# A change to a kernel

A Trainium2 kernel in raw Bass. Each change is traced through the code before it is run; then its result is given, and at the end why.

## The inputs

The reference program's inputs, by name, type and shape:

~~~text
x: float32 [128, 64, 128]
ctx_1024: float32 [128, 64, 128]
mask_1x1xSxS2_if1: int32 [1, 1, 64, 64]
mask_BxS2_if1: int32 [128, 64]
g_xattn: float32 [4]
g_ffn: float32 [4]
L0_xattn_Wq: float32 [128, 128]
L0_xattn_Wk: float32 [128, 128]
L0_xattn_Wv: float32 [128, 128]
L0_xattn_Wp: float32 [128, 128]
L0_xattn_bp: float32 [128]
L0_ffn_ln_gamma: float32 [128]
L0_ffn_ln_beta: float32 [128]
L0_ffn_router_w: float32 [8, 128]
L0_ffn_gate_up_w: float32 [8, 768, 128]
L0_ffn_down_w: float32 [8, 128, 384]
L0_ffn_shared_gate_up_w: float32 [256, 128]
L0_ffn_shared_down_w: float32 [128, 128]
L1_xattn_Wq: float32 [128, 128]
L1_xattn_bq: float32 [128]
L1_xattn_Wk: float32 [128, 128]
L1_xattn_bk: float32 [128]
L1_xattn_Wv: float32 [128, 128]
L1_xattn_bv: float32 [128]
L1_xattn_Wo: float32 [128, 128]
L1_xattn_bo: float32 [128]
L1_ffn_gate_w: float32 [8, 128]
L1_ffn_gate_b: float32 [8]
L1_ffn_rms_w: float32 [8]
L1_ffn_w1: float32 [8, 128, 256]
L1_ffn_b1: float32 [8, 256]
L1_ffn_w2: float32 [8, 256, 128]
L1_ffn_b2: float32 [8, 128]
L2_xattn_w_q: float32 [128, 128]
L2_xattn_w_k: float32 [128, 128]
L2_xattn_w_v: float32 [128, 128]
L2_xattn_w_o: float32 [128, 128]
L2_ffn_weight: float32 [128, 128]
L2_ffn_bias: float32 [128]
L3_xattn_Wq: float32 [16, 128, 8]
L3_xattn_bq: float32 [16, 8]
L3_xattn_Wk: float32 [16, 128, 8]
L3_xattn_bk: float32 [16, 8]
L3_xattn_Wv: float32 [16, 128, 8]
L3_xattn_bv: float32 [16, 8]
L3_xattn_Wo: float32 [128, 128]
L3_xattn_bo: float32 [128]
L3_ffn_router_w: float32 [8, 128]
L3_ffn_w1: float32 [8, 512, 128]
L3_ffn_b1: float32 [8, 512]
L3_ffn_w2: float32 [8, 128, 512]
L3_ffn_b2: float32 [8, 128]
~~~

## The kernel

This version passes the check below. Parts that the changes do not touch are left out, as marked.

~~~python
from contextlib import ExitStack
import numpy as np
import concourse.bass as bass
from concourse import mybir
F32 = mybir.dt.float32
F16 = mybir.dt.float16
BF16 = mybir.dt.bfloat16
F8 = mybir.dt.float8e4
I32 = mybir.dt.int32
ALU = mybir.AluOpType
ACT = mybir.ActivationFunctionType
AX = mybir.AxisListType.X
P = 128
BATCH, SEQ, D = 128, 64, 128
# ... lines 15 to 17 left out
LT = 4
CW = LT * P
CHUNKS = TILES // LT
NP = CHUNKS + 1
# ... lines 22 to 29 left out
GROUPS = {1: [2 * E]}
K0 = 4
N_CONST = 19
N_INIT = 17
# ... lines 34 to 41 stand in the diff
SLOT = 256
NB = 2 * TOK // SLOT + E
XROWS = E * (REGION + SLOT)
YROWS = 2 * TOK + 2 * E * SLOT
# ... lines 46 to 50 left out
def program(nc, a, out):
    xg = nc.dram_tensor("xg", (XROWS, XW), F32, kind="Internal").ap()
    yg = nc.dram_tensor("yg", (YROWS, D), F32, kind="Internal").ap()
    with ExitStack() as ctx:
# ... lines 55 to 59 left out
        def sem(name):
            sems[name] = ctx.enter_context(nc.semaphore(name))
            return sems[name]
        x_sb = sb("x_sb", [P, (TILES + LT) * D])
        work = sb("work", [P, 4096])
        sc = work[:, 0:2048].rearrange("p (b h k) -> p b h k", b=2, h=H)
        pT = work[:, 2048:4096].rearrange("p (b n) -> p b n", b=2)
        hbuf = work[:, 0:2560].rearrange("p (b n) -> p b n", b=5)
# ... lines 68 to 78 stand in the diff
        ctxT = sb("ctxT", [P, 2, CW])
        w_att = sb("w_att", [P, 6, D])
        xn = sb("xn", [P, LT, D])
        xT = sb("xT", [P, 2, CW])
        qT = sb("qT", [P, 2, CW])
        kT = sb("kT", [P, CW])
# ... lines 85 to 88 left out
        gbo = sb("gbo", [P, D])
# ... lines 90 to 92 left out
        ident = sb("ident", [P, P])
# ... lines 94 to 100 left out
        tg = sb("tg", [P, 8])
        st = sb("st", [P, LT, 6])
        mv = sb("mv", [P, LT, 2])
        ve = sb("ve", [P, LT])
        rstd = sb("rstd", [P, LT])
        mhalf = sb("mhalf", [P, LT])
        eps = sb("eps", [P, LT])
# ... lines 108 to 135 left out
        mst = sb("mst", [P, GT, 6])
        mmv = sb("mmv", [P, GT, 2])
        mrstd = sb("mrstd", [P, 2, GT])
# ... lines 139 to 156 left out
        wq16 = sb("wq16", [P, D], BF16)
        bias2 = sb("bias2", [P, D])
# ... lines 159 to 161 left out
        psY = psum("psY", 512)
        psX = psum("psX", 512)
# ... lines 164 to 167 left out
        const_in, x_in, kexp_in = map(sem, ("const_in", "x_in", "kexp_in"))
        ctx_in = [sem("ctx_in0"), sem("ctx_in1")]
        watt_in, wffn_in, mask_in, out_done, x_rest = map(sem, ("watt_in", "wffn_in", "mask_in", "out_done", "x_rest"))
        init, setup, wq_ok, phase_done = map(sem, ("init", "setup", "wq_ok", "phase_done"))
        ln_mv, ln_eps, ln_rstd, ln_xn = map(sem, ("ln_mv", "ln_eps", "ln_rstd", "ln_xn"))
        xt_ps, xt_sb = map(sem, ("xt_ps", "xt_sb"))
        q_ps, q_ev, rope1, kt_ok, v_ok = map(sem, ("q_ps", "q_ev", "rope1", "kt_ok", "v_ok"))
        s_ps, s_max, s_sub, p_ok, t_ps, pt_ok, pv_ps, rd_ok, at_sb = map(
            sem, ("s_ps", "s_max", "s_sub", "p_ok", "t_ps", "pt_ok", "pv_ps", "rd_ok", "at_sb"))
        s_go, ln_d = map(sem, ("s_go", "ln_d"))
        bv_ok, gb_ps, gb_ok, x_b, y_ps, x_up = map(sem, ("bv_ok", "gb_ps", "gb_ok", "x_b", "y_ps", "x_up"))
        m_ok, b2_ps, b2_ok = map(sem, ("m_ok", "b2_ps", "b2_ok"))
        x_g = sem("x_g")
        FF = {}
        for n in (1,):
            FF[n] = {k: sem(f"{k}{n}") for k in ("up_ps", "act_ok", "dn_ps", "g_done", "r_ps", "r_seq", "r_act", "r_exp")}
# ... lines 184 to 204 stand in the diff
            return per * u + plus if i is None else i * (2 * per) + (per * u + plus)
        def barrier(e, n):
            e.drain().then_inc(phase_done, 1)
            e.wait_ge(phase_done, 5 * (n + 1))
        def xs(i, u, t, n=1):
            if i is None:
                return x_sb[:, (u * LT + t) * D:(u * LT + t + n) * D]
            return x_sb[:, bass.ds(i * (2 * CW) + (u * LT + t) * D, n * D)]
# ... lines 213 to 222 left out
        def ahead(u, s, by):
            return u + (s + by) // LT, (s + by) % LT
        def v3(ap, n):
            return ap.rearrange("p (a b) -> p a b", a=n)
        block = ctx.enter_context(nc.Block())
        @block.sync
        def _(sp):
# ... lines 230 to 253 left out
            def attention(lay):
# ... lines 255 to 274 left out
                def masks(i, u):
                    at = slice(u * LT, u * LT + LT) if i is None else bass.ds(sp.snap(i * (2 * LT) + u * LT), LT)
                    sp.wait_ge(m_ok, val(i, u, 1, 1))
                    for b in range(2):
                        src = a["mask_bk"][:, b, at, :]
                        sp.dma_start(m_int[:, b, :, :], src.broadcast_to([P, LT, SEQ])).then_inc(mask_in, 16)
# ... lines 281 to 305 left out
                def turn(i, u):
                    ctx_load(i, u + 3)
                    if lay == 1 and u + 3 < CHUNKS:
                        y_load(i, u + 3)
                    if lay == 2:
                        masks(i, u + 2)
                    spread_k(i, u + 2)
# ... lines 313 to 325 left out
            def experts(lay):
                m = MO[lay]
                sp.wait_ge(m["tab"], 1)
                for x in range(E):
                    row = sp.value_load(padrow[0:1, x:x + 1], min_val=0, max_val=XROWS - SLOT)
# ... lines 331 to 337 left out
                def rows_in(j):
# ... lines 339 to 342 left out
                    row = sp.value_load(table[0:1, j, 0:1], min_val=0, max_val=XROWS - SLOT)
                    sp.dma_start(xin[:, b, :, :], xg[bass.ds(row, SLOT), :].rearrange("(t p) d -> p t d", p=P))                        .then_inc(m[f"xl{b}"], 16)
                for j in range(NB):
                    rows_in(j)
            def results_in():
                m = MO[3]
                for u in range(CHUNKS):
                    if u >= 4:
                        sp.wait_ge(m["c_ok"], u - 3)
                    sp.dma_start(yfin[u % 4], yg[u * 2 * CW:(u + 1) * 2 * CW, :].rearrange("(t p c) d -> p t c d", p=P, c=2))\
                        .then_inc(m[f"yi{u % 4}"], 16)
            attention(0)
            barrier(sp, 0)
            barrier(sp, 1)
            experts(0)
            barrier(sp, 2)
            attention(1)
            barrier(sp, 3)
# ... lines 361 to 371 stand in the diff
            e = pool
            for s in CREDITED:
                e.sem_inc(s, K0)
# ... lines 375 to 397 left out
            def ln(ph, i, u):
                n = val(i, u, 1, ph * NP + 1)
                e.wait_ge(ln_mv, n)
                e.tensor_tensor(ve[:, :], mv[:, :, 1], eps[:, :], ALU.add).then_inc(ln_eps, 1)
                e.wait_ge(ln_eps, n)
                e.tensor_tensor(rstd[:, :], ve[:, :], mhalf[:, :], ALU.pow).then_inc(ln_rstd, 1)
# ... lines 404 to 440 left out
            def attention(lay):
# ... lines 442 to 453 left out
                def turn(i, u):
# ... lines 455 to 463 left out
                turn(None, 0)
                turn(None, 1)
                with e.Fori(0, (CHUNKS - 4) // 2) as i:
                    turn(i, 2)
# ... lines 468 to 473 stand in the diff
                    b = (c % 2) * LT
                    e.wait_ge(m["mv"], c + 1)
                    e.tensor_scalar(mrstd[:, 0, b:b + LT], mmv[:, b:b + LT, 1], EPS, None, ALU.add).then_inc(m["ve"], 1)
                    e.wait_ge(m["ve"], c + 1)
                    e.tensor_tensor(mrstd[:, 1, b:b + LT], mrstd[:, 0, b:b + LT],
                                    mhalf[:, 0:1].broadcast_to([P, LT]), ALU.pow).then_inc(m["rstd"], 1)
                def scatter(k):
                    g, c, t0 = k // 8, k // 4 % 2, 2 * (k % 4)
                    if k % 8 == 0:
                        e.wait_ge(m["seq"], MSTEPS[lay] * (g + 1))
                    for t in range(t0, t0 + 2):
                        e.indirect_dma_start(
                            out=xg, out_offset=bass.IndirectOffsetOnAxis(ap=posi[:, g, c, t:t + 1], axis=0),
                            in_=ring[g % 4][:, t, :], in_offset=None, bounds_check=XROWS - 1)\
                            .then_inc(m[f"sd{g % 4}"], 16)
# ... lines 489 to 513 left out
            def dispatch(lay):
# ... lines 515 to 517 left out
                def norm(g):
# ... lines 519 to 525 left out
                        e.tensor_scalar(mrstd[:, g % 2, :], mmv[:, :, 1], EPS, None, ALU.add).then_inc(m["ve"], 1)
# ... lines 527 to 548 left out
            def feed_forward(lay):
                ln(FFP[lay], None, 0)
                if lay == 1:
                    route1(None, 0)
                with e.Fori(0, CHUNKS // 2) as i:
                    for u in range(2):
                        ln(FFP[lay], i, u + 1)
                        if lay == 1:
                            route1(i, u + 1)
            def results_out(lay):
# ... lines 559 to 568 left out
            attention(0)
            barrier(e, 0)
            dispatch(0)
            barrier(e, 1)
            results_out(0)
            barrier(e, 2)
            attention(1)
# ... lines 576 to 589 stand in the diff
                e.tensor_tensor(y[:, :, 0, :], y[:, :, 0, :], y[:, :, 1, :], ALU.add).then_inc(MO[3]["y2"], 1)
        @block.scalar
        def _(act):
            e = act
# ... lines 594 to 596 left out
            e.activation(tg[:, :], tg[:, :], ACT.Tanh).then_inc(setup, 1)
            def xt(ph, i, u):
                n = val(i, u, 1, ph * NP + 1)
                e.wait_ge(xt_ps, n)
                if i is not None or u >= 2:
# ... lines 602 to 604 left out
                    else:
                        e.wait_ge(FF[1]["up_ps"], val(i, u - 1, sum(GROUPS[1]), K0))
                e.activation(xT[:, u % 2, :], psX[:, :], ACT.Copy).then_inc(xt_sb, 1)
# ... lines 608 to 612 left out
            def k_out(lay, i, u):
# ... lines 614 to 624 left out
            def v_out(lay, i, u):
# ... lines 626 to 640 left out
            def q_out(lay, i, u):
                if i is not None or u >= 2:
                    e.wait_ge(s_ps, val(i, u - 1, LT, K0 + lay * NS))
                kw = {} if lay in (0, 2) else {"bias": vec[:, (8 if lay == 1 else 9):(9 if lay == 1 else 10)]}
                q_use(lay, i, u, QUSES[lay] - 1, qT[:, u % 2, :], scale=ATTN_SCALE, **kw)
            def exps(lay, i, u, s):
                e.wait_ge(s_sub, val(i, u, LT, K0 + lay * NS + s + 1))
                e.activation(sc[:, s % 2], sc[:, s % 2], ACT.Exp).then_inc(p_ok, 1)
            def p_high(lay, i, u, s):
                e.wait_ge(t_ps, val(i, u, LT, K0 + lay * NT + s + 1))
                e.wait_ge(pv_ps, val(i, u, LT, K0 + lay * TILES + s - 1))
                e.activation(pT[:, s % 2, :], psT[:, :], ACT.Copy).then_inc(pt_ok, 1)
            def inverse(lay, i, u):
                e.wait_ge(pv_ps, val(i, u, LT, K0 + lay * TILES + LT))
                e.wait_ge(at_sb, val(i, u, 1, K0 + lay * CHUNKS))
                e.activation(rden[:, :], psY[:, :], ACT.Ln).then_inc(ln_d, 1)
                e.wait_ge(ln_d, val(i, u, 1, lay * CHUNKS + 1))
                e.activation(rden[:, :], rden[:, :], ACT.Exp, scale=-1.0).then_inc(rd_ok, 1)
# ... lines 659 to 666 left out
            def attention(lay):
# ... lines 668 to 678 left out
                def turn(i, u):
                    for s in range(LT):
# ... lines 681 to 688 left out
                        if s == 2:
                            k_out(lay, i, u + 2)
                    inverse(lay, i, u)
                turn(None, 0)
                turn(None, 1)
                with e.Fori(0, (CHUNKS - 4) // 2) as i:
                    turn(i, 2)
# ... lines 696 to 701 stand in the diff
                    e.wait_ge(m["xt_ps"], c + 1)
                    if c >= 1:
                        e.wait_ge(m["r_ps"], c)
                    e.activation(v32[:, :], psX[:, :], ACT.Copy).then_inc(m["xt_sb"], 1)
                def logits_out(c):
                    e.wait_ge(m["r_ps"], c + 1)
                    if c >= 2:
                        e.wait_ge(m["seq"], MSTEPS[lay] * (c // 2 - 1) + 2)
                    b = c % 2 * LT * E
                    e.activation(lgt[:, b:b + LT * E], psX[:, 0:LT * E], ACT.Copy).then_inc(m["lg"], 1)
                def expo(g):
                    e.wait_ge(m["seq"], MSTEPS[lay] * g + 2)
                    e.activation(mlg[:, 1, :], mlg[:, 0, :], ACT.Exp).then_inc(m["exp"], 1)
                def rank_out(g):
                    e.wait_ge(m["rank_ps"], g + 1)
                    if g >= 1:
                        e.wait_ge(m["seq"], MSTEPS[lay] * (g - 1) + 21)
                    e.activation(rnk[:, :], psX[:, GT * E:2 * GT * E], ACT.Copy).then_inc(m["rk"], 1)
# ... lines 720 to 730 left out
                for u in range(CHUNKS + 4):
                    inside = u < CHUNKS
# ... lines 733 to 759 left out
            def feed_forward(lay):
                if lay == 2:
                    return
                ph = FFP[lay]
# ... lines 764 to 816 left out
            def experts(lay):
# ... lines 818 to 827 left out
                def weights_in(j):
# ... lines 829 to 833 left out
                    row = e.value_load(table[0:1, j, 1:2], min_val=0, max_val=(E - 1) * P)
# ... lines 835 to 866 left out
            attention(0)
            barrier(e, 0)
            dispatch(0)
            barrier(e, 1)
            experts(0)
            barrier(e, 2)
            attention(1)
# ... lines 874 to 886 stand in the diff
                e.dma_start(out_t[:, u * LT:(u + 1) * LT, :],
                            x_sb[:, u * CW:(u + 1) * CW].rearrange("p (t d) -> p t d", d=D)).then_inc(out_done, 16)
            e.wait_ge(out_done, 16 * CHUNKS)
        @block.tensor
        def _(pe):
# ... lines 892 to 894 left out
            def ln_t(ph, i, u):
                n = val(i, u, 1, ph * NP + 1)
                e.wait_ge(ln_xn, n)
                if ph in ATT and (i is not None or u >= 4):
                    e.wait_ge(x_up, val(i, u - 4, 1, K0 + ATT.index(ph) * CHUNKS + 1))
                if ph in ATT and i is None and u in (1, 2, 3):
                    e.wait_ge(xt_sb, ph * NP + u)
                if ph not in ATT and (i is not None or u > 0):
                    e.wait_ge(xt_sb, val(i, u, 1, ph * NP))
# ... lines 904 to 910 left out
            def k_proj(lay, i, u):
                e.wait_ge(ctx_in[u % 2], ctx_count(lay, i, u))
                for j, w in enumerate((1, 4) if lay == 0 else (1,)):
                    q_free(lay, i, u, j)
                    e.matmul(psQ[:, :], w_att[:, w, :], ctxT[:, u % 2, :], start=True, stop=True).then_inc(q_ps, 1)
            def v_proj(lay, i, u):
                for j, w in enumerate((2, 5) if lay == 0 else (2,)):
                    q_free(lay, i, u, j + (2 if lay == 0 else 1))
                    for t in range(2 * LT):
                        for par in range(2):
                            m = e.matmul(psQ[64 * par:64 * par + 64, t * SEQ:(t + 1) * SEQ], ctxT[:, u % 2, t * SEQ:(t + 1) * SEQ],
                                         w_att[:, w, 64 * par:64 * par + 64], start=True, stop=True)
                    m.then_inc(q_ps, 1)
            def q_proj(lay, i, u):
                e.wait_ge(xt_sb, val(i, u, 1, ATT[lay] * NP + 1))
                q_free(lay, i, u, QUSES[lay] - 1)
                e.matmul(psQ[:, :], w_att[:, 0, :], xT[:, u % 2, :], start=True, stop=True).then_inc(q_ps, 1)
            def scores(lay, i, u, s):
# ... lines 929 to 951 left out
            def p_turn(lay, i, u, s):
                e.wait_ge(p_ok, val(i, u, LT, lay * NS + s + 1))
                e.wait_ge(pt_ok, val(i, u, LT, lay * NT + s + K0))
                for r in range(PAIRS):
                    m = e.transpose(psT[:, r * P:(r + 1) * P], sc[:, s % 2, 2 * r:2 * r + 2, :].rearrange("p a b -> p (a b)"), ident[:, :])
                m.then_inc(t_ps, 1)
            def weigh(lay, i, u, s):
# ... lines 959 to 984 left out
            def out_proj(lay, i, u):
                e.wait_ge(at_sb, val(i, u, 1, lay * CHUNKS + 1 + K0))
                if i is not None or u + 3 <= CHUNKS:
                    e.wait_ge(xt_sb, val(i, u + 3, 1, ATT[lay] * NP + 1))
                elif u >= 1:
                    e.wait_ge(x_up, val(i, u, 1, lay * CHUNKS + K0))
                for t in range(LT):
                    m = e.matmul(psX[:, t * D:(t + 1) * D], aT[:, t * P:(t + 1) * P], w_att[:, 3, :], start=True, stop=True)
                m.then_inc(y_ps, 1)
            def attention(lay):
# ... lines 995 to 1005 left out
                def turn(i, u):
                    for s in range(LT):
# ... lines 1008 to 1018 left out
                        if s == 3 and (i is not None or u > 0):
                            out_proj(lay, i, u - 1)
                turn(None, 0)
                turn(None, 1)
                with e.Fori(0, (CHUNKS - 4) // 2) as i:
                    turn(i, 2)
                    turn(i, 3)
# ... lines 1026 to 1031 stand in the diff
                    e.wait_ge(m["xn"], c + 1)
                    e.wait_ge(x_up, K0 + lay * CHUNKS + c + 2 if c + 2 <= CHUNKS else K0 + (lay + 1) * CHUNKS)
                    for t in range(LT):
                        mm = e.transpose(psX[:, t * P:(t + 1) * P], ring[c // 2 % 4][:, c % 2 * LT + t, 0:D], ident[:, :])
                    mm.then_inc(m["xt_ps"], 1)
                def route(c):
                    e.wait_ge(m["xt_sb"], c + 1)
                    for t in range(LT):
                        mm = e.matmul(psX[:, t * E:(t + 1) * E], v32[:, t * P:(t + 1) * P], rw[:, 2, :], start=True, stop=True)
                    mm.then_inc(m["r_ps"], 1)
                def rank(g):
                    e.wait_ge(m["seq"], MSTEPS[lay] * g + 18)
# ... lines 1044 to 1061 left out
                for u in range(CHUNKS + 4):
                    inside = u < CHUNKS
# ... lines 1064 to 1102 left out
            def dispatch(lay):
                m = MO[lay]
                def turn_x(g, c):
                    n = 2 * g + c
                    if c == 0:
                        e.wait_ge(m["xn"], g + 1)
                    if n >= 1:
                        e.wait_ge(m["xt_sb"], n)
                    for t in range(LT):
                        mm = e.transpose(psX[:, t * P:(t + 1) * P], gio[:, g % 2, c * LT + t, 0:D], ident[:, :])
                    mm.then_inc(m["xt_ps"], 1)
# ... lines 1114 to 1161 left out
            def experts(lay):
                m, n = MO[lay], HB[lay]
                def turn_x(j):
                    b = j % WBUF
                    e.wait_ge(m[f"xl{b}"], 16 * (j // WBUF + 1))
                    if j >= 1:
                        e.wait_ge(m["t_sb"], j)
                    for t in range(2):
                        mm = e.transpose(psX[:, t * P:(t + 1) * P], xin[:, b, t, 0:D], ident[:, :])
                    mm.then_inc(m["t_ps"], 1)
# ... lines 1172 to 1194 left out
                def down(j):
                    b, w = j % 2, wg[:, j % WBUF, :]
                    e.wait_ge(m["h_ok" if lay == 0 else "act_ok"], j + 1)
                    if j >= 1:
                        e.wait_ge(m["y_ok" if lay == 0 else "b_ok"], j)
# ... lines 1200 to 1206 left out
                turn_x(0)
                for j in range(NB):
                    if j + 1 < NB:
                        turn_x(j + 1)
                    up(j)
                    if j >= 1:
                        down(j - 1)
# ... lines 1214 to 1234 stand in the diff
                    if hb == 0:
                        e.wait_ge(xt_sb, val(i, u, 1, ph * NP + 1))
                    e.wait_ge(f["act_ok"], val(i, u, nb, K0 + hb - 3))
                    e.matmul(psU[n % 4], w_ffn[:, hb * P:(hb + 1) * P], xT[:, u % 2, :], start=True, stop=True)\
                        .then_inc(f["up_ps"], 1)
                def down(i, u, hb):
                    n = u * nb + hb
                    y = psG[u % 2]
                    if hb == 0:
                        e.wait_ge(f["g_done"], val(i, u, 1, K0 - 1))
                    e.wait_ge(f["act_ok"], val(i, u, nb, K0 + hb + 1))
# ... lines 1246 to 1251 left out
                e.matmul(psY[:, 0:D], ones[:, :], b2[:, :], start=True, stop=True).then_inc(b2_ps, 1)
# ... lines 1253 to 1271 left out
            barrier(e, 1)
            experts(0)
            barrier(e, 2)
            attention(1)
# ... lines 1276 to 1289 stand in the diff
            e.wait_ge(init, N_INIT)
            e.wait_ge(const_in, 16 * N_CONST)
            e.wait_ge(x_in, 16)
            e.tensor_copy(ident16[:, :], ident[:, :])
# ... lines 1294 to 1296 left out
            e.tensor_scalar(w, w, 448.0, -448.0, ALU.min, ALU.max).then_inc(wq_ok, 1)
            e.wait_ge(wq_ok, 1)
            e.tensor_scalar(wq8[:, 0, :], w, 0.5, None, ALU.mult, saturate=False)
            e.tensor_scalar(half, w, 16.0, -16.0, ALU.min, ALU.max)
            e.tensor_tensor(big, w, w, ALU.mult).then_inc(wq_ok, 1)
            e.wait_ge(wq_ok, 2)
            e.tensor_scalar(wq8[:, 1, :], half, 1.0, None, ALU.mult, saturate=False)
            e.tensor_scalar(big, big, 256.0, None, ALU.is_gt).then_inc(wq_ok, 1)
            e.wait_ge(wq_ok, 3)
            e.tensor_scalar(full, wq8[:, 0, :], 2.0, None, ALU.mult).then_inc(wq_ok, 1)
# ... lines 1307 to 1313 left out
            def ln(ph, i, u):
                ln_stats(i, u)
                ln_apply(ph, i, u)
            def ln_stats(i, u):
                for t in range(LT):
                    m = e.bn_stats(st[:, t, :], xs(i, u, t))
                e.drain()
                for t in range(LT):
                    m = e.bn_aggr(mv[:, t, :], st[:, t, :])
                m.then_inc(ln_mv, 1)
            def ln_apply(ph, i, u):
                n = val(i, u, 1, ph * NP + 1)
                e.wait_ge(ln_rstd, n)
                e.wait_ge(ln_mv, n)
                if i is not None or ph * NP + u > 0:
                    e.wait_ge(xt_ps, val(i, u, 1, ph * NP))
                for t in range(LT):
                    m = e.tensor_scalar(xn[:, t, :], xs(i, u, t), mv[:, t, 0:1], rstd[:, t:t + 1], ALU.subtract, ALU.mult)
                m.then_inc(ln_xn, 1)
            def over_keys(col):
                return col.rearrange("p (a b) -> p a b", b=1).broadcast_to([P, H, SEQ])
            def shift(lay, i, u, s):
                n = val(i, u, LT, lay * NS + s + 1)
                e.wait_ge(s_ps, val(i, u, LT, K0 + lay * NS + s + 1))
                e.wait_ge(t_ps, val(i, u, LT, K0 + lay * NT + s - 1))
                src = v3(psS[:, :], H)
                e.tensor_reduce(mx[:, :], src, AX, ALU.max).then_inc(s_max, 1)
                e.wait_ge(s_max, n)
                e.tensor_tensor(sc[:, s % 2], src, over_keys(mx[:, :]), ALU.subtract).then_inc(s_sub, 1)
            def normalise(lay, i, u):
                e.wait_ge(rd_ok, val(i, u, 1, lay * CHUNKS + 1))
                e.wait_ge(y_ps, val(i, u, 1, K0 + lay * CHUNKS))
                e.tensor_tensor(aT[:, :], psO[:, :], rden[:, :], ALU.mult).then_inc(at_sb, 1)
            def x_update(lay, i, u):
                e.wait_ge(y_ps, val(i, u, 1, K0 + lay * CHUNKS + 1))
                if lay != 2:
                    e.wait_ge(x_b, val(i, u, 1, (lay - lay // 3) * CHUNKS + 1))
                e.scalar_tensor_tensor(xs(i, u, 0, LT), psX[:, :], tg[:, lay:lay + 1], xs(i, u, 0, LT),
                                       ALU.mult, ALU.add).then_inc(x_up, 1)
            def masks(i, u):
                e.wait_ge(mask_in, val(i, u, 32, 32))
                e.tensor_scalar(negm[:, u % 2], m_int[:, :, :, :], 0.0, -NEG, ALU.is_equal, ALU.mult).then_inc(m_ok, 1)
# ... lines 1356 to 1365 left out
            def attention(lay):
# ... lines 1367 to 1378 left out
                def turn(i, u):
# ... lines 1380 to 1395 left out
                    normalise(lay, i, u)
                turn(None, 0)
                turn(None, 1)
                with e.Fori(0, (CHUNKS - 4) // 2) as i:
                    turn(i, 2)
                    turn(i, 3)
                turn(None, CHUNKS - 2)
# ... lines 1403 to 1408 stand in the diff
                    return mlg[:, k, :].rearrange("p (t x) -> p t x", t=GT)
                def over8(c):
                    return c.rearrange("p (a b) -> p a b", b=1).broadcast_to([P, GT, E])
                def col(k):
                    return over8(mcol[:, k, :])
                def row(k):
                    return rbc[:, k:k + 1, :].broadcast_to([P, GT, E])
                def steps(g, first):
                    k = [MSTEPS[lay] * g + first]
                    def step(fn, *args):
                        e.wait_ge(m["seq"], k[0])
                        fn(*args).then_inc(m["seq"], 1)
                        k[0] += 1
                    return step
                def stats(c):
# ... lines 1424 to 1432 left out
                def apply(c):
# ... lines 1434 to 1502 left out
                for u in range(CHUNKS + 5):
                    odd = u % 2 == 1 and u >= 5
                    done = u % 2 == 0 and u >= 6
                    ga, gb, gn = (u - 5) // 2, (u - 6) // 2, (u - 4) // 2
                    inside = u < CHUNKS
# ... lines 1508 to 1548 left out
            def dispatch(lay):
# ... lines 1550 to 1554 left out
                def row(k):
                    return rbc[:, k:k + 1, :].broadcast_to([P, GT, E])
                def stats(g):
                    for t in range(GT):
                        e.bn_stats(mst[:, t, :], xs(None, 2 * g, t))
                    e.drain()
                    for t in range(GT):
                        mm = e.bn_aggr(mmv[:, t, :], mst[:, t, :])
                    mm.then_inc(m["mv"], 1)
                def apply(g):
# ... lines 1565 to 1606 left out
                    e.tensor_tensor(mask16[:, :, :], msel[:, g, 0, :, :], msel[:, g, 1, :, :], ALU.add).then_inc(m["seq"], 1)
                    k[0] += 1
                    e.wait_ge(m["seq"], k[0])
                    e.tensor_reduce(mcol[:, 8, :], mask16[:, :, :].rearrange("p t x -> p x t"), AX, ALU.add).then_inc(m["seq"], 1)
                    k[0] += 1
                    e.wait_ge(m["seq"], k[0])
                    e.tensor_tensor(macc[:, lay // 3, (g + 1) % 2, :], macc[:, lay // 3, g % 2, :], mcol[:, 8, :], ALU.add).then_inc(m["seq"], 1)
# ... lines 1614 to 1707 left out
            def experts(lay):
# ... lines 1709 to 1724 left out
                    e.tensor_tensor(flag, xin[:, b, :, D], eb[:, 1, j:j + 1].broadcast_to([P, 2]), ALU.is_equal).then_inc(m["row"], 1)
                    e.wait_ge(m["row"], 4 * j + 1)
                    e.tensor_tensor(yidx[:, b, :], xin[:, b, :, D + 1], flag, ALU.subtract).then_inc(m["row"], 1)
                    e.tensor_tensor(part, xin[:, b, :, D + 2], flag, ALU.mult).then_inc(m["row"], 1)
                    e.wait_ge(m["row"], 4 * j + 3)
                    e.tensor_tensor(ygate[:, b, :], xin[:, b, :, D + 3], part, ALU.add).then_inc(m["row"], 1)
# ... lines 1731 to 1753 left out
            def gating(i, u, part):
# ... lines 1755 to 1775 left out
                if part == 2:
# ... lines 1777 to 1779 left out
                    step(e.tensor_scalar_add, rs[:, 6, :], rs[:, 5, :], 1e-6)
                    step(e.reciprocal, rs[:, 7, :], rs[:, 6, :])
                    step(e.tensor_tensor, rs[:, 7, :], rs[:, 7, :], rs[:, 5, :], ALU.mult)
                    step(e.tensor_scalar, ng[:, u % 2, :], rs[:, 7, :], tg[:, 5:6], None, ALU.mult)
# ... lines 1784 to 1815 stand in the diff
                    e.wait_ge(f["r_seq"], val(i, u, RSTEPS[1], RSTEPS[1]))
                    for t in range(LT):
                        m = e.scalar_tensor_tensor(xs(i, u, t), gbo[:, :], ng[:, u % 2, t:t + 1], xs(i, u, t), ALU.mult, ALU.add)
                    m.then_inc(x_g, 1)
                    e.wait_ge(x_g, val(i, u, 1, 1))
                    e.wait_ge(f["dn_ps"], val(i, u, nb, K0 + nb))
                    e.wait_ge(f["g_done"], val(i, u, 1, K0))
# ... lines 1823 to 1840 left out
            barrier(e, 1)
            experts(0)
            barrier(e, 2)
            attention(1)
# ... lines 1845 to 1859 stand in the diff
    import concourse.bacc as bacc
    from concourse.bass_utils import run_bass_kernel_spmd
    def arr(name):
        return np.asarray(inputs[name])
# ... lines 1864 to 1939 left out
~~~

## The check

Each version is built for the chip and then run in the instruction-level simulator with its race detector on. The run must end, and the outputs must be finite and agree with the reference within bounds. A version can fail by a data race, a semaphore race, a deadlock, NaN or inf, wrong values, a read of memory that it has not written, or a refusal by the build. The simulator fills memory that was never written with NaN and refuses most reads of bytes that still belong to an earlier tile.

## Change 1, to the kernel above

~~~diff
--- before.py
+++ after.py
@@ -34,8 +34,8 @@
 RSTEPS = {1: 13}
 REXP = {1: (7,)}
 QUSES = [5, 3, 3, 3]
-ATT = [0, 1, 3, 5]
-FFP = {1: 2, 2: 4}
+ATT = [0, 1, 3, 4]
+FFP = {1: 2}
 GT = 8
 NG = TILES // GT
 REGION = TOK + 256
@@ -68,11 +68,12 @@
         sg = work[:, 2560:3584].rearrange("p (b n) -> p b n", b=2)
         acc = work[:, 3584:4096].rearrange("p (t d) -> p t d", t=LT)
         wqs = work[:, 0:512].rearrange("p (a d) -> p a d", a=4)
-        xq8 = work[:, 0:128].bitcast(F8)
-        xq16 = work[:, 128:640].bitcast(BF16).rearrange("p (b n) -> p b n", b=2)
-        y16 = work[:, 640:896].bitcast(F16)
         kexp = sb("kexp", [P, 2, PAIRS, CW])
         w_ffn = sb("w_ffn", [P, 4096])
+        xnq = w_ffn[:, 0:512].rearrange("p (t d) -> p t d", t=LT)
+        xq8 = w_ffn[:, 512:640].bitcast(F8)
+        xq16 = w_ffn[:, 640:896].bitcast(BF16)
+        y16 = w_ffn[:, 896:1152].bitcast(F16)
         wg = w_ffn[:, 0:WBUF * 1156].rearrange("p (b n) -> p b n", b=WBUF)
         mh = work[:, 0:2048].rearrange("p (b n) -> p b n", b=2)
         msg = work[:, 2048:3584].rearrange("p (b n) -> p b n", b=2)
@@ -184,21 +185,21 @@
         MO = {}
         for n in (0, 3):
             MO[n] = {k: sem(f"m_{k}{n}") for k in (
-                "mv", "ve", "rstd", "xn", "xt_ps", "xt_sb", "r_ps", "seq", "exp", "rank_ps", "sc_done",
+                "mv", "ve", "rstd", "xn", "xt_ps", "xt_sb", "r_ps", "seq", "exp", "rank_ps",
                 "cnt_ps", "tab", "t_ps", "t_sb", "up_ps", "act_ok", "h_ok", "dn_ps", "y_ok",
-                "row", "y2", "b_ok", "c_ok", "lg", "rk", "nrm")}
+                "row", "y2", "c_ok") + (("sc_done",) if n == 0 else ("lg", "rk", "b_ok"))}
             for k in range(WBUF):
                 MO[n][f"xl{k}"] = sem(f"m_xl{k}_{n}")
                 MO[n][f"wl{k}"] = sem(f"m_wl{k}_{n}")
                 MO[n][f"ys{k}"] = sem(f"m_ys{k}_{n}")
-            for k in range(4):
-                MO[n][f"sd{k}"] = sem(f"m_sd{k}_{n}")
+            for k in range(2 if n == 0 else 4):
                 MO[n][f"yi{k}"] = sem(f"m_yi{k}_{n}")
+        for k in range(4):
+            MO[3][f"sd{k}"] = sem(f"m_sd{k}_3")
         su_ps, su_act, su_h, sd_ps, su_x = map(sem, ("su_ps", "su_act", "su_h", "sd_ps", "su_x"))
         zero_done, pad_done = map(sem, ("zero_done", "pad_done"))
-        q8_ok, q16_ok, f_ps, f16_ok, fb_ok, x_f = map(sem, ("q8_ok", "q16_ok", "f_ps", "f16_ok", "fb_ok", "x_f"))
-        CREDITED = [pt_ok, s_sub, t_ps, pv_ps, at_sb, y_ps, x_up, s_ps,
-                    f_ps, f16_ok, fb_ok, q16_ok, x_f]
+        FQ = {k: sem(f"f2_{k}") for k in ("mv", "ve", "rstd", "xn", "t_ps", "go8", "q8", "go16", "q16", "y_ps", "y16", "gb", "b", "x")}
+        CREDITED = [pt_ok, s_sub, t_ps, pv_ps, at_sb, y_ps, x_up, s_ps]
         for n in FF:
             CREDITED += [FF[n][k] for k in ("dn_ps", "g_done", "act_ok", "up_ps")]
         def val(i, u, per, plus):
@@ -361,11 +362,10 @@
             barrier(sp, 4)
             attention(2)
             barrier(sp, 5)
+            attention(3)
             barrier(sp, 6)
-            attention(3)
+            experts(3)
             barrier(sp, 7)
-            experts(3)
-            barrier(sp, 8)
             results_in()
         @block.gpsimd
         def _(pool):
@@ -468,6 +468,35 @@
                     turn(i, 3)
                 turn(None, CHUNKS - 2)
                 turn(None, CHUNKS - 1)
+            def attention_quantised(lay):
+                def norm(i, u):
+                    b = (u % 2) * LT
+                    e.wait_ge(FQ["mv"], val(i, u, 1, -1))
+                    e.tensor_tensor(mrstd[:, 0, b:b + LT], mmv[:, b:b + LT, 1], eps[:, :], ALU.add).then_inc(FQ["ve"], 1)
+                    e.wait_ge(FQ["ve"], val(i, u, 1, -1))
+                    e.tensor_tensor(mrstd[:, 1, b:b + LT], mrstd[:, 0, b:b + LT], mhalf[:, :], ALU.pow).then_inc(FQ["rstd"], 1)
+                def bias(i, u):
+                    e.wait_ge(FQ["xn"], val(i, u, 1, -2))
+                    e.tensor_tensor(v3(xs(i, u - 3, 0, LT), LT), v3(xs(i, u - 3, 0, LT), LT),
+                                    gbo[:, :].rearrange("p (a d) -> p a d", a=1).broadcast_to([P, LT, D]), ALU.add)\
+                        .then_inc(FQ["b"], 1)
+                def turn(i, u):
+                    if u + 2 <= CHUNKS:
+                        ln(ATT[lay], i, u + 2)
+                    if 2 <= u < CHUNKS + 2:
+                        norm(i, u)
+                    if 3 <= u < CHUNKS + 3:
+                        bias(i, u)
+                ln(ATT[lay], None, 0)
+                ln(ATT[lay], None, 1)
+                e.wait_ge(FQ["gb"], 1)
+                for u in range(4):
+                    turn(None, u)
+                with e.Fori(0, (CHUNKS - 6) // 2) as i:
+                    turn(i, 4)
+                    turn(i, 5)
+                for u in range(CHUNKS - 2, CHUNKS + 3):
+                    turn(None, u)
             def attention_routed(lay):
                 m = MO[lay]
                 def norm(c):
@@ -576,14 +605,12 @@
             barrier(e, 3)
             feed_forward(1)
             barrier(e, 4)
-            attention(2)
+            attention_quantised(2)
             barrier(e, 5)
-            feed_forward(2)
+            attention_routed(3)
             barrier(e, 6)
-            attention_routed(3)
+            results_out(3)
             barrier(e, 7)
-            results_out(3)
-            barrier(e, 8)
             for u in range(CHUNKS):
                 y = yfin[u % 4]
                 e.wait_ge(MO[3][f"yi{u % 4}"], 16 * (u // 4 + 1))
@@ -696,6 +723,56 @@
                     turn(i, 3)
                 turn(None, CHUNKS - 2)
                 turn(None, CHUNKS - 1)
+            def attention_quantised(lay):
+                def to16(i, u):
+                    e.wait_ge(FQ["q8"], val(i, u, 1, -2))
+                    if u >= 4:
+                        e.wait_ge(FQ["y_ps"], val(i, u, 1, -3))
+                    e.sem_inc(FQ["go16"], 1)
+                    e.activation(xq16[:, :], xq8[:, :], ACT.Copy).then_inc(FQ["q16"], 1)
+                def y_out(i, u):
+                    e.wait_ge(FQ["y_ps"], val(i, u, 1, -2))
+                    if u >= 4:
+                        e.wait_ge(FQ["x"], val(i, u, 1, -3))
+                    e.activation(y16[:, :], psX[:, :], ACT.Copy).then_inc(FQ["y16"], 1)
+                e.preload_act_table_set("natural_log_exp_and_others")
+                k_out(lay, None, 0)
+                v_out(lay, None, 0)
+                xt(ATT[lay], None, 0)
+                q_out(lay, None, 0)
+                k_out(lay, None, 1)
+                xt(ATT[lay], None, 1)
+                exps(lay, None, 0, 0)
+                exps(lay, None, 0, 1)
+                p_high(lay, None, 0, 0)
+                def turn(i, u):
+                    inside = u < CHUNKS
+                    quantised = 3 <= u < CHUNKS + 3
+                    for s in range(LT):
+                        if s == 1 and inside:
+                            q_out(lay, i, u + 1)
+                        if s == 3 and quantised:
+                            y_out(i, u)
+                        if s == 3 and u + 2 <= CHUNKS:
+                            xt(ATT[lay], i, u + 2)
+                        if inside:
+                            p_high(lay, i, *ahead(u, s, 1))
+                            exps(lay, i, *ahead(u, s, 2))
+                        if s == 0 and inside:
+                            v_out(lay, i, u + 1)
+                        if s == 2 and quantised:
+                            to16(i, u)
+                        if s == 2 and inside:
+                            k_out(lay, i, u + 2)
+                    if inside:
+                        inverse(lay, i, u)
+                for u in range(4):
+                    turn(None, u)
+                with e.Fori(0, (CHUNKS - 6) // 2) as i:
+                    turn(i, 4)
+                    turn(i, 5)
+                for u in range(CHUNKS - 2, CHUNKS + 3):
+                    turn(None, u)
             def attention_routed(lay):
                 m = MO[lay]
                 def turned(c):
@@ -874,13 +951,12 @@
             barrier(e, 3)
             feed_forward(1)
             barrier(e, 4)
-            attention(2)
+            attention_quantised(2)
             barrier(e, 5)
+            attention_routed(3)
             barrier(e, 6)
-            attention_routed(3)
+            experts(3)
             barrier(e, 7)
-            experts(3)
-            barrier(e, 8)
             out_t = out.rearrange("(t p) d -> p t d", p=P)
             for u in range(CHUNKS):
                 e.wait_ge(MO[3]["c_ok"], u + 1)
@@ -1026,6 +1102,61 @@
                 turn(None, CHUNKS - 2)
                 turn(None, CHUNKS - 1)
                 out_proj(lay, None, CHUNKS - 1)
+            def attention_quantised(lay):
+                def turn_x(i, u):
+                    e.wait_ge(FQ["xn"], val(i, u, 1, -2))
+                    e.wait_ge(x_up, val(i, min(u, CHUNKS + 1), 1, K0 + lay * CHUNKS - 1))
+                    for t in range(LT):
+                        m = e.transpose(psX[:, t * P:(t + 1) * P], xnq[:, t, :], ident[:, :])
+                    m.then_inc(FQ["t_ps"], 1)
+                def linear(i, u):
+                    e.wait_ge(FQ["q16"], val(i, u, 1, -2))
+                    for t in range(LT):
+                        m = e.matmul(psX[:, t * D:(t + 1) * D], xq16[:, t * P:(t + 1) * P], wq16[:, :], start=True, stop=True)
+                    m.then_inc(FQ["y_ps"], 1)
+                e.wait_ge(wq_ok, 8)
+                e.wait_ge(watt_in, 16 * (lay + 1))
+                k_proj(lay, None, 0)
+                v_proj(lay, None, 0)
+                ln_t(ATT[lay], None, 0)
+                q_proj(lay, None, 0)
+                k_proj(lay, None, 1)
+                ln_t(ATT[lay], None, 1)
+                scores(lay, None, 0, 0)
+                scores(lay, None, 0, 1)
+                p_turn(lay, None, 0, 0)
+                def turn(i, u):
+                    inside = u < CHUNKS
+                    quantised = 3 <= u < CHUNKS + 3
+                    for s in range(LT):
+                        if inside:
+                            scores(lay, i, *ahead(u, s, 2))
+                        if s == 1 and inside:
+                            q_proj(lay, i, u + 1)
+                        if s == 1 and quantised:
+                            turn_x(i, u)
+                        if s == 3 and quantised:
+                            e.wait_ge(FQ["y16"], val(i, u, 1, -2))
+                        if s == 3 and u + 2 <= CHUNKS:
+                            ln_t(ATT[lay], i, u + 2)
+                        if inside:
+                            p_turn(lay, i, *ahead(u, s, 1))
+                            weigh(lay, i, u, s)
+                        if s == 0 and inside:
+                            v_proj(lay, i, u + 1)
+                        if s == 2 and quantised:
+                            linear(i, u)
+                        if s == 2 and inside:
+                            k_proj(lay, i, u + 2)
+                        if s == 3 and 0 < u <= CHUNKS:
+                            out_proj(lay, i, u - 1)
+                for u in range(4):
+                    turn(None, u)
+                with e.Fori(0, (CHUNKS - 6) // 2) as i:
+                    turn(i, 4)
+                    turn(i, 5)
+                for u in range(CHUNKS - 2, CHUNKS + 3):
+                    turn(None, u)
             def attention_routed(lay):
                 m = MO[lay]
                 def turn_x(c):
@@ -1214,21 +1345,6 @@
                 down(NB - 1)
             def feed_forward(lay):
                 ph = FFP[lay]
-                if lay == 2:
-                    e.wait_ge(wq_ok, 8)
-                    def quant_out(i, u):
-                        e.wait_ge(q16_ok, val(i, u, 1, 1 + K0))
-                        e.wait_ge(f16_ok, val(i, u, 1, K0))
-                        for t in range(LT):
-                            m = e.matmul(psY[:, t * D:(t + 1) * D], xq16[:, u % 2, t * P:(t + 1) * P], wq16[:, :],
-                                         start=True, stop=True)
-                        m.then_inc(f_ps, 1)
-                    ln_t(ph, None, 0)
-                    with e.Fori(0, CHUNKS // 2) as i:
-                        for u in range(2):
-                            quant_out(i, u)
-                            ln_t(ph, i, u + 1)
-                    return
                 f, nb = FF[1], sum(GROUPS[1])
                 def up(i, u, hb):
                     n = u * nb + hb
@@ -1276,14 +1392,12 @@
             barrier(e, 3)
             feed_forward(1)
             barrier(e, 4)
-            attention(2)
+            attention_quantised(2)
             barrier(e, 5)
-            feed_forward(2)
+            attention_routed(3)
             barrier(e, 6)
-            attention_routed(3)
+            experts(3)
             barrier(e, 7)
-            experts(3)
-            barrier(e, 8)
         @block.vector
         def _(dve):
             e = dve
@@ -1403,6 +1517,76 @@
                 turn(None, CHUNKS - 1)
                 x_update(lay, None, CHUNKS - 2)
                 x_update(lay, None, CHUNKS - 1)
+            def attention_quantised(lay):
+                def stats(i, u):
+                    b = u % 2 * LT
+                    if u >= 4:
+                        e.wait_ge(FQ["xn"], val(i, u, 1, -3))
+                    for t in range(LT):
+                        e.bn_stats(mst[:, b + t, :], xs(i, u - 2, t))
+                    e.drain()
+                    for t in range(LT):
+                        m = e.bn_aggr(mmv[:, b + t, :], mst[:, b + t, :])
+                    m.then_inc(FQ["mv"], 1)
+                def apply(i, u):
+                    b = u % 2 * LT
+                    e.wait_ge(FQ["rstd"], val(i, u, 1, -1))
+                    e.wait_ge(FQ["mv"], val(i, u, 1, -1))
+                    if u >= 3:
+                        e.wait_ge(FQ["t_ps"], val(i, u, 1, -2))
+                    for t in range(LT):
+                        m = e.tensor_scalar(xnq[:, t, :], xs(i, u - 2, t), mmv[:, b + t, 0:1], mrstd[:, 1, b + t:b + t + 1],
+                                            ALU.subtract, ALU.mult)
+                    m.then_inc(FQ["xn"], 1)
+                def to8(i, u):
+                    e.wait_ge(FQ["t_ps"], val(i, u, 1, -2))
+                    if u >= 4:
+                        e.wait_ge(FQ["q16"], val(i, u, 1, -3))
+                    e.sem_inc(FQ["go8"], 1)
+                    e.tensor_scalar(xq8[:, :], psX[:, :], 240.0, -240.0, ALU.min, ALU.max, saturate=False).then_inc(FQ["q8"], 1)
+                def update(i, u):
+                    e.wait_ge(FQ["y16"], val(i, u, 1, -3))
+                    e.wait_ge(FQ["b"], val(i, u, 1, -3))
+                    e.scalar_tensor_tensor(xs(i, u - 4, 0, LT), y16[:, :], tg[:, 6:7], xs(i, u - 4, 0, LT),
+                                           ALU.mult, ALU.add).then_inc(FQ["x"], 1)
+                masks(None, 0)
+                e.tensor_scalar(gbo[:, :], bias2[:, :], tg[:, 6:7], None, ALU.mult).then_inc(FQ["gb"], 1)
+                ln(ATT[lay], None, 0)
+                ln(ATT[lay], None, 1)
+                for s in range(2):
+                    shift(lay, None, 0, s)
+                def turn(i, u):
+                    inside = u < CHUNKS
+                    for s in range(LT):
+                        if inside:
+                            shift(lay, i, *ahead(u, s, 2))
+                        if s == 0:
+                            if 2 <= u < CHUNKS + 2:
+                                x_update(lay, i, u - 2)
+                            if inside:
+                                masks(i, u + 1)
+                            if 4 <= u < CHUNKS + 4:
+                                update(i, u)
+                        if s == 1:
+                            if u + 2 <= CHUNKS:
+                                ln_stats(i, u + 2)
+                            if 2 <= u < CHUNKS + 2:
+                                stats(i, u)
+                            if 3 <= u < CHUNKS + 3:
+                                to8(i, u)
+                        if s == 2 and u + 2 <= CHUNKS:
+                            ln_apply(ATT[lay], i, u + 2)
+                        if s == 3 and 2 <= u < CHUNKS + 2:
+                            apply(i, u)
+                    if inside:
+                        normalise(lay, i, u)
+                for u in range(4):
+                    turn(None, u)
+                with e.Fori(0, (CHUNKS - 6) // 2) as i:
+                    turn(i, 4)
+                    turn(i, 5)
+                for u in range(CHUNKS - 2, CHUNKS + 4):
+                    turn(None, u)
             def attention_routed(lay):
                 m = MO[lay]
                 def per8(k):
@@ -1784,32 +1968,6 @@
                     assert k[0] == total
             def feed_forward(lay):
                 ph = FFP[lay]
-                if lay == 2:
-                    def quantise(i, u):
-                        if i is not None or u >= 2:
-                            e.wait_ge(f_ps, val(i, u - 1, 1, K0))
-                        e.wait_ge(xt_ps, val(i, u, 1, ph * NP + 1))
-                        e.tensor_scalar(kT[:, :], psX[:, :], 240.0, -240.0, ALU.min, ALU.max).then_inc(xt_sb, 1)
-                        e.drain()
-                        e.tensor_copy(xq8[:, :], kT[:, :], saturate=False)
-                        e.drain()
-                        e.tensor_copy(xq16[:, u % 2, :], xq8[:, :]).then_inc(q16_ok, 1)
-                    ln(ph, None, 0)
-                    quantise(None, 0)
-                    with e.Fori(0, CHUNKS // 2) as i:
-                        for u in range(2):
-                            ln_stats(i, u + 1)
-                            e.wait_ge(f_ps, val(i, u, 1, 1 + K0))
-                            e.tensor_copy(y16[:, :], psY[:, :]).then_inc(f16_ok, 1)
-                            e.wait_ge(f16_ok, val(i, u, 1, 1 + K0))
-                            e.tensor_tensor(acc[:, :, :], v3(y16[:, :], LT), bias2[:, :].rearrange("p (a b) -> p a b", a=1)
-                                            .broadcast_to([P, LT, D]), ALU.add).then_inc(fb_ok, 1)
-                            e.wait_ge(fb_ok, val(i, u, 1, 1 + K0))
-                            e.scalar_tensor_tensor(xs(i, u, 0, LT), acc[:, :, :].rearrange("p a b -> p (a b)"),
-                                                   tg[:, 6:7], xs(i, u, 0, LT), ALU.mult, ALU.add).then_inc(x_f, 1)
-                            ln_apply(ph, i, u + 1)
-                            quantise(i, u + 1)
-                    return
                 f, nb = FF[1], sum(GROUPS[1])
                 def combine1(i, u):
                     y = psG[u % 2]
@@ -1845,15 +2003,13 @@
             barrier(e, 3)
             feed_forward(1)
             barrier(e, 4)
-            attention(2)
+            attention_quantised(2)
             barrier(e, 5)
-            feed_forward(2)
-            barrier(e, 6)
             attention_routed(3)
             block_table(3)
+            barrier(e, 6)
+            experts(3)
             barrier(e, 7)
-            experts(3)
-            barrier(e, 8)
             for u in range(CHUNKS):
                 combine_out(u)
 def kernel(**inputs):
~~~

### Trace

1. The diff, in order.
   - `ATT`/`FFP`: phase 4 becomes layer 3's attention, and feed-forward phase 4 goes.
   - `xnq`, `xq8`, `xq16` and `y16` become views of `w_ffn[:, 0:1152]`.
   - Semaphores: `MO` is trimmed, `FQ` replaces the `q8_ok` family, and `CREDITED` shrinks.
   - SP and the other engines: one barrier fewer.
   - Pool: `norm`, `bias`, turns 0 to 18.
   - ACT: `to16`, `y_out`.
   - PE: `turn_x`, `linear` through `psX`.
   - DVE: `stats`, `apply`, `to8`, `update`, turns 0 to 19, and `gbo` rewritten.
   - The old quantised feed-forward is removed from PE and DVE.

2. Phase numbers. TILES is 64, so CHUNKS = 16 and NP = 17. Layer 2 has ph 3, so `ln` waits from 52. Phases 0, 1 and 2 leave 51. The prologue does `ln` 0 and 1, and turns 0 to 14 do 2 to 16 (`u + 2 <= CHUNKS`), which makes 17. Layer 3 begins at 4*17. This agrees on Pool, DVE, PE and ACT.

3. Turn coverage. Turns 0 to 3 are static. The Fori runs (16-6)/2 = 5 trips of turns 4 and 5, giving 4 to 13. The tail is 14 to 18, and to 19 on DVE. Guards such as `if u >= 4` hold for both loop values.

4. Views. `xnq` is columns 0:512, `xq8` is 128 words = 512 fp8, `xq16` is 256 words = 512 bf16, and `y16` is 256 words = 512 fp16. They are disjoint, and `work` stays free for `sc` and `pT`. Is `w_ffn` still live? The feed-forward of layer 1 ends at barrier 4 and expert weights are used after barrier 6. Any SP prefetch into it stands in left-out lines. Each view is written before it is read: `xnq` by `apply`, `xq8` by `to8`, `xq16` by `to16`, `y16` by `y_out`.

5. FQ counts at turn 3. `turn_x` waits `xn` >= 1, given by `apply(2)`. `to8(3)` waits `t_ps` >= 1. `to16(3)` waits `q8` >= 1. `linear(3)` waits `q16` >= 1. `y_out(3)` waits `y_ps` >= 1. Pool `bias(3)` waits `xn` >= 1. `update(4)` waits `y16` >= 1 and `b` >= 1. At turn 10: `turn_x` needs `xn` 8, from `apply(9)`, and `y_out(10)` needs `x` 7, from `update(10)`, which reads the value of turn 9. At turn 18 `turn_x` needs `xn` 16, from `apply(17)`, and `update(19)` needs 16 of `y16` and `b`. No cycle appears.

6. Reuse of the single buffers. `apply(u)` waits `t_ps` u-2, the transpose that read `xnq` in the same turn. `to8(u)` waits `q16` u-3, the last read of `xq8`. `to16(u)` waits `y_ps` u-3, the last read of `xq16`. `mrstd` halves: `norm(u)` follows `mv` from `stats(u)`, which waits `xn` u-3, that is `apply(u-2)`. All closed.

7. `psX`. In turn u, `turn_x` waits `x_up` for `x_update(u-2)`, the reader of the last `out_proj`. `linear` follows `q16`, behind `q8`, the reader of the transposes. PE then waits `y16` before `ln_t(u+2)`, and `out_proj` waits `xt_sb`. For turn 17 the count is 4+32+16, reached by `x_update(15)`. For turn 18 `min(u, 17)` keeps the same count. No bank overlap.

8. `x_sb` across engines. Pool `bias(u)` changes chunk u-3 after `apply(u-1)` has read it (`xn` u-2). DVE `update(u)` changes chunk u-4 after `b` u-3. The value is x + bias2*tg6 + y16*tg6, the old sum regrouped. `gbo` is written by DVE and Pool waits `FQ["gb"]`. Closed.

9. `x_sb` inside DVE. `x_update(u-2)` writes chunk u-2 at s == 0, and `stats(u)` reads `xs(i, u - 2, t)` at s == 1. What orders them? The Trainium skill's page on VectorE says the pipeline DRAIN does not make a same-engine read-after-write safe, and that a semaphore or one intervening DVE op was measured to remove the stale read. Turns 2 to 14: `ln_stats(i, u + 2)` runs between them and holds `e.drain()`. Turn 15: `u + 2 = 17`, so no `ln_stats`, but `shift` at s == 1 increments `s_max` after `x_update(13)` and waits for it. A later in-order instruction has finished there, the idiom that setup uses for `half`.

10. Turn 16 is not `inside`: no `shift`, no `masks`, no `ln_stats`. The DVE stream is `x_update(14)`; wait `y16` >= 13; wait `b` >= 13; `update(16)` on chunk 12; wait `xn` >= 13; `bn_stats(..., xs(None, 14, t))`. Does any of these waits imply `x_up` = 4+32+15? `y16` 13 comes from turn 15, whose `turn_x` waited only for `x_update(13)`. `b` 13 waits on `xn` 13, which is `apply(14)`. None follows `x_update(14)`. The first drain comes after these `bn_stats`.

11. Turn 17 repeats it: `x_update(15)`, `update(17)` with waits of 14, `stats` with `xn` >= 14, then a read of chunk 15. Again only `update` lies between, with no wait on its completion. The measured cure by an intervening op is chip timing, not an ordering edge. The surrounding code puts a wait or drain on such pairs (`s_max`, `x_g`, `wq_ok`, the drain between `bn_stats` and `bn_aggr`).

12. Remaining places. `go8` and `go16` are incremented and never waited on in the printed lines. Barriers 0 to 7 match on all five engines. `MO` keys in printed uses survive: `h_ok`/`y_ok` for 0, `act_ok`/`b_ok` for 3, `sd` only in 3. Operands are legal: Pool touches only SBUF, and fp8, bf16 and fp16 outputs go to SBUF.

13. Weighing. Counts, PSUM turns and aliases close. The tail turns 16 and 17 lose the drain and waits that ordered `x_update` before `stats`, on every schedule, leaving a same-engine read after write on `x_sb` without an edge. The forecast is a data race reported there, with some doubt whether the detector accepts the intervening `update`.

Verdict before the run: it fails with a data race (chance of passing: 27 in 100).

### Result

The version failed with a data race.

~~~text
RaceCondition: Single-core race (core 0)
READ(x_sb) without proper synchronization with prior op WRITE(x_sb) which is DVE instruction #2891, but this READ is only synchronized with DVE instructions through #2885.
Prior Instruction I-27669 : DVE TensorScalarPtr wait:S[y_ps]>=51 out=[dt.float32@x_sb_set+7168:[[8704, 128], [1, 512]]] in=[dt.float32@psX_set:[[512, 128], [1, 512]], dt.float32@tg_set+2:[[8, 128], [1, 1]], dt.float32@x_sb_set+7168:[[8704, 128], [1, 512]]] op0=AluOpType.mult reverse0=False op1=AluOpType.add reverse1=False apply_transpose=False is_tensor_scalar_addr=False is_scalar_tensor_tensor=True is_tensor_tensor_scan=False negate_second_output=False  update:S[x_up]++1
Current Instruction I-27674 : DVE BNStats wait:S[f2_xn]>=13 out=[dt.float32@mst_set:[[48, 128], [1, 6]]] in=[dt.float32@x_sb_set+7168:[[8704, 128], [1, 128]]] 
~~~

## Why change 1 failed

Another version passed the same check. Against the failing version:

~~~diff
--- before.py
+++ after.py
@@ -1520,8 +1520,8 @@
             def attention_quantised(lay):
                 def stats(i, u):
                     b = u % 2 * LT
-                    if u >= 4:
-                        e.wait_ge(FQ["xn"], val(i, u, 1, -3))
+                    e.wait_ge(x_up, val(i, u, 1, K0 + lay * CHUNKS - 1))
+                    e.sem_inc(FQ["go8"], 1)
                     for t in range(LT):
                         e.bn_stats(mst[:, b + t, :], xs(i, u - 2, t))
                     e.drain()
~~~

The message names `x_update(14)` and the first `bn_stats` of `stats(16)`. Offset 7168 is 14*512, and `y_ps` >= 51 is 4+32+14+1. In turn 16 `inside` is false and `u + 2 <= CHUNKS` fails, so the `shift` waits and the drain in `ln_stats` are absent. Between write and read stand `update(16)` and `e.wait_ge(FQ["xn"], val(i, u, 1, -3))`, that is 13, which `apply(14)` met in turn 14. Neither these waits nor any earlier one covers the write: by the message, DVE completion is known only through #2885, while the write is #2891.

Deciding rule, from the message: a DVE read needs a wait or drain that covers the earlier DVE write.

The repair line `e.wait_ge(x_up, val(i, u, 1, K0 + lay * CHUNKS - 1))` asks 51 in turn 16, exactly the count after `x_update(14)`, and 52 in turn 17. It is a real completion wait, so it cures the edge. The added `go8` increment orders no data.

In the replaced kernel, barrier 5 with its drain separated layer 2's attention from its quantised statistics.

On a chip, the Trainium skill's VectorE page measured that one intervening DVE op removes the stale read, and `update(16)` is one. Harm is thus unlikely, though the page still treats such a pair as needing a semaphore. Not run.

The trace in hindsight. Steps 9 to 11 decided it. Step 10 gave the reported pair: chunk 14, `xn` >= 13, and no implied `x_up` of 51. Recounted, `turn_x` of turn 15 asks 50, which is `x_update(13)`, and `b` 13 rests on `apply(14)`. Step 2's "TILES is 64" rested on a left-out line; the row of 8704 = 68*128 in the message confirms it. Step 4 left any SP prefetch into `w_ffn` open. The result settles step 13's doubt: an intervening `update` is no ordering for the detector. Step 11's second pair, chunk 15 in turn 17, is not named by the message; the passing version waits for 52 there, so it lacks that fault.

To carry over. When a stage is pipelined past the end of a loop, check in the tail turns every same-engine read after write whose only wait or drain belonged to work that the tail guards switch off.
